# First version of a fused layernorm, grouped-query ALiBi attention and low-rank expert gate kernel, with hand-placed semaphores and a three-slot software pipeline over groups and query blocks

A Trainium2 kernel in raw Bass, reviewed for correctness before it was run.

## The reference

~~~python
import numpy as np
import jax
import jax.numpy as jnp
def _softmax(x, axis=-1):
    return jax.nn.softmax(x, axis=axis)
def _gelu(x):
    return jax.nn.gelu(x, approximate=True)
def _silu(x):
    return jax.nn.silu(x)
def _sigmoid(x):
    return jax.nn.sigmoid(x)
def _layernorm(x, axis=-1, eps=1e-05):
    m = jnp.mean(x, axis=axis, keepdims=True)
    v = jnp.var(x, axis=axis, keepdims=True)
    return (x - m) / jnp.sqrt(v + eps)
def _scatter_add(tgt, idx, src, axis=0):
    return tgt.at[idx].add(src)
def _segment_sum(src, seg, n):
    return jax.ops.segment_sum(src, seg, n)
kernel_name = 'mk_recurrent_d1_jaxref_r8_5989d0'
def setup_inputs(seed: int=0):
    np.random.seed(seed)
    _w = jnp.asarray
    def _L0_attn_setup():
        import jax, jax.numpy as jnp
        import numpy as np
        import math
        B, S, DM = (1, 256, 512)
        H, HKV, HD = (32, 8, 128)
        EPS = 1e-06
        NEG_INF = -1e+30
        def _alibi_slopes(n_heads: int) -> np.ndarray:
            start = 2 ** (-2 ** (-(math.log2(n_heads) - 3)))
            return np.array([start * start ** i for i in range(n_heads)], dtype=np.float32)
        def _rmsnorm(t, w):
            tf = t.astype(jnp.float32)
            inv = jax.lax.rsqrt(jnp.mean(tf * tf, axis=-1, keepdims=True) + EPS)
            return (tf * inv * w).astype(t.dtype)
        key = jax.random.key(seed)
        ks = jax.random.split(key, 5)
        std = 0.02
        return {'x': jax.random.normal(ks[0], (B, S, DM), dtype=jnp.float32), 'Wq': jax.random.normal(ks[1], (H * HD, DM), dtype=jnp.float32) * std, 'Wk': jax.random.normal(ks[2], (HKV * HD, DM), dtype=jnp.float32) * std, 'Wv': jax.random.normal(ks[3], (HKV * HD, DM), dtype=jnp.float32) * std, 'Wo': jax.random.normal(ks[4], (H * HD, DM), dtype=jnp.float32).T * (std / math.sqrt(2 * 32)), 'q_norm_w': jnp.ones((HD,), dtype=jnp.float32), 'k_norm_w': jnp.ones((HD,), dtype=jnp.float32)}
    _L0_attn_in = _L0_attn_setup()
    def _L0_ffn_setup():
        import jax, jax.numpy as jnp
        import numpy as np
        ALPHA = 32
        R = 16
        SCALING = ALPHA / R
        key = jax.random.key(seed)
        k1, k2, k3, k4 = jax.random.split(key, 4)
        B_, S, D = (4, 256, 512)
        H, r, O = (8, R, 512)
        x = jax.random.normal(k1, (B_, S, D), dtype=jnp.float32)
        A = jax.random.normal(k2, (H, r, D), dtype=jnp.float32) * 0.02
        Bm = jax.random.normal(k3, (H, O, r), dtype=jnp.float32) * 0.02
        Wr = jax.random.normal(k4, (H, D), dtype=jnp.float32) * 0.02
        br = jnp.zeros((H,), dtype=jnp.float32)
        return {'x': x, 'A': A, 'B': Bm, 'Wr': Wr, 'br': br}
    _L0_ffn_in = _L0_ffn_setup()
    _d = {'L0_attn_x': _L0_attn_in['x'], 'L0_attn_Wq': _L0_attn_in['Wq'], 'L0_attn_Wk': _L0_attn_in['Wk'], 'L0_attn_Wv': _L0_attn_in['Wv'], 'L0_attn_Wo': _L0_attn_in['Wo'], 'L0_attn_q_norm_w': _L0_attn_in['q_norm_w'], 'L0_attn_k_norm_w': _L0_attn_in['k_norm_w'], 'L0_ffn_A': _L0_ffn_in['A'], 'L0_ffn_B': _L0_ffn_in['B'], 'L0_ffn_Wr': _L0_ffn_in['Wr'], 'L0_ffn_br': _L0_ffn_in['br']}
    _x0 = _d['L0_attn_x']
    _d['L0_attn_x'] = jax.random.normal(jax.random.fold_in(jax.random.key(seed), 1), (2, 512, 512), dtype=_x0.dtype)
    del _x0
    return _d
def reference(L0_attn_x, L0_attn_Wq, L0_attn_Wk, L0_attn_Wv, L0_attn_Wo, L0_attn_q_norm_w, L0_attn_k_norm_w, L0_ffn_A, L0_ffn_B, L0_ffn_Wr, L0_ffn_br):
    def _L0_attn_ref(x, Wq, Wk, Wv, Wo, q_norm_w, k_norm_w):
        import jax, jax.numpy as jnp
        import numpy as np
        import math
        B, S, DM = (1, 256, 512)
        H, HKV, HD = (32, 8, 128)
        EPS = 1e-06
        NEG_INF = -1e+30
        def _alibi_slopes(n_heads: int) -> np.ndarray:
            start = 2 ** (-2 ** (-(math.log2(n_heads) - 3)))
            return np.array([start * start ** i for i in range(n_heads)], dtype=np.float32)
        def _rmsnorm(t, w):
            tf = t.astype(jnp.float32)
            inv = jax.lax.rsqrt(jnp.mean(tf * tf, axis=-1, keepdims=True) + EPS)
            return (tf * inv * w).astype(t.dtype)
        b, s, _ = x.shape
        G = H // HKV
        q = (x @ Wq.T).reshape(b, s, H, HD).transpose(0, 2, 1, 3)
        k = (x @ Wk.T).reshape(b, s, HKV, HD).transpose(0, 2, 1, 3)
        v = (x @ Wv.T).reshape(b, s, HKV, HD).transpose(0, 2, 1, 3)
        q = _rmsnorm(q, q_norm_w)
        k = _rmsnorm(k, k_norm_w)
        qg = q.reshape(b, HKV, G, s, HD)
        scores = jnp.einsum('bkgqd,bksd->bkgqs', qg, k) / math.sqrt(HD)
        slopes = jnp.asarray(_alibi_slopes(H)).reshape(HKV, G)
        pos = jnp.arange(s, dtype=jnp.float32)
        rel = pos[None, :] - pos[:, None]
        bias = jnp.where(rel > 0, NEG_INF, slopes[:, :, None, None] * rel)
        attn = jax.nn.softmax(scores + bias[None], axis=-1)
        out = jnp.einsum('bkgqs,bksd->bkgqd', attn, v)
        out = out.reshape(b, H, s, HD).transpose(0, 2, 1, 3).reshape(b, s, H * HD)
        return out @ Wo.T
    def _L0_ffn_ref(x, A, B, Wr, br):
        import jax, jax.numpy as jnp
        import numpy as np
        ALPHA = 32
        R = 16
        SCALING = ALPHA / R
        H = A.shape[0]
        router_logits = jnp.einsum('bsd,hd->bsh', x, Wr) + br
        scores = H * jax.nn.softmax(router_logits, axis=-1)
        low = jnp.einsum('bsd,hrd->bshr', x, A)
        out = jnp.einsum('bshr,hor,bsh->bso', low, B, scores)
        return SCALING * out
    x = L0_attn_x
    xn = _layernorm(x, axis=-1)
    s = _L0_attn_ref(xn, L0_attn_Wq, L0_attn_Wk, L0_attn_Wv, L0_attn_Wo, L0_attn_q_norm_w, L0_attn_k_norm_w)
    g = _silu(_L0_ffn_ref(xn, L0_ffn_A, L0_ffn_B, L0_ffn_Wr, L0_ffn_br))
    x = x + s * g
    return x
_drawn_inputs = setup_inputs
def setup_inputs(seed=0):
    import zlib
    import numpy as np
    out = dict(_drawn_inputs(seed))
    spreads = {'L0_attn_q_norm_w': (1.0, 0.6), 'L0_attn_k_norm_w': (1.0, 0.6), 'L0_ffn_br': (0.0, 0.8)}
    factors = {'L0_attn_Wq': 8.0,
     'L0_attn_Wk': 8.0,
     'L0_attn_Wv': 8.0,
     'L0_attn_Wo': 8.0,
     'L0_ffn_A': 8.0,
     'L0_ffn_B': 8.0,
     'L0_ffn_Wr': 8.0}
    for name, (base, spread) in spreads.items():
        noise = np.random.default_rng([zlib.crc32(name.encode()), seed]).standard_normal(out[name].shape)
        drawn = base * np.exp(spread * noise) if base else spread * noise
        out[name] = jnp.asarray(drawn.astype(out[name].dtype))
    for name, factor in factors.items():
        out[name] = (out[name] * factor).astype(out[name].dtype)
    return out
~~~

## The kernel

A first version; none has passed the check yet.

The kernel normalises x once, keeps its transpose in SBUF as a high and a low F32R part, and computes the SiLU gate from the routed low-rank experts. It then streams the eight key/value groups: projection for block t+2, q/k transposes for block t+1 and attention for block t share one slot, so PE, ACT, DVE and Pool work at the same time. Near-fp32 accuracy comes from three F32R matmuls per product, except for the scores of each batch's first query block, which are one plain F32 matmul. The ALiBi slope and the 1/sqrt(d) factor are folded into the RMS scale, so that one DVE instruction yields the negated logits and their minimum.

~~~python
from contextlib import ExitStack
import numpy as np
import concourse.bass as bass
from concourse import mybir
F32 = mybir.dt.float32
F32R = mybir.dt.float32r
ALU = mybir.AluOpType
ACT = mybir.ActivationFunctionType
AX = mybir.AxisListType
P = 128
BATCH, SEQ, DM = 2, 512, 512
HEADS, GROUPS, HD = 32, 8, 128
HPG = HEADS // GROUPS
QB = SEQ // P
BLOCKS = BATCH * QB
UNITS = GROUPS * BLOCKS
KC = DM // P
QW = HPG * HD
NORMED = HPG + 1
QK = NORMED * HD
QKV = QK + HD
EXPERTS, RANK = 8, 16
LOW = EXPERTS * RANK
AW = 256
FFN_SCALE = 2.0 * EXPERTS
LN_EPS, RMS_EPS = 1e-5, 1e-6
MASKED = 1e30
HUGE = 3e38
C_IDENT = 0
C_DIST = C_IDENT + P
C_SLOPE = C_DIST + SEQ
C_FACTOR = C_SLOPE + HEADS
C_END = C_FACTOR + GROUPS * NORMED
def constants():
    import math
    start = 2 ** (-2 ** (-(math.log2(HEADS) - 3)))
    slopes = np.array([start * start ** i for i in range(HEADS)], dtype=np.float32)
    c = np.zeros((P, C_END), np.float32)
    c[:, C_IDENT:C_DIST] = np.eye(P)
    d = np.arange(P)[:, None] + (SEQ - P) - np.arange(SEQ)[None, :]
    c[:, C_DIST:C_SLOPE] = np.where(d < 0, MASKED, d)
    c[:, C_SLOPE:C_FACTOR] = slopes
    f = np.ones((GROUPS, NORMED))
    f[:, :HPG] = -1.0 / (slopes.astype(np.float64).reshape(GROUPS, HPG) * math.sqrt(HD))
    c[:, C_FACTOR:] = f.reshape(1, -1)
    return c
def counter(per_unit):
    n = len(per_unit)
    def value(g, t, e):
        return g * sum(per_unit) + (t // n) * sum(per_unit) + sum(per_unit[:t % n]) + e
    return value
ONE = counter([1] * BLOCKS)
TWO = counter([2] * BLOCKS)
PER_HEAD = counter([HPG] * BLOCKS)
PER_KEY_BLOCK = counter([i + 1 for i in range(QB)] * BATCH)
QK_PARTS = counter(([1] + [2] * (QB - 1)) * BATCH)
def keys_of(t):
    return t % QB + 1
def build(nc, x, wqkv, wo, aw, bt, br, qkw, consts, y):
    with ExitStack() as ctx:
        def sb(name, shape, dt=F32):
            return ctx.enter_context(nc.sbuf_tensor(name, [P, *shape], dt))
        def psum(name, shape):
            return ctx.enter_context(nc.psum_tensor(name, [P, *shape], F32))
        def sem(name):
            return ctx.enter_context(nc.semaphore(name))
        cst = sb("cst", [C_END])
        ident = cst[:, C_IDENT:C_DIST]
        qkw_sb = sb("qkw_sb", [2])
        br_sb = sb("br_sb", [EXPERTS])
        x_sb = sb("x_sb", [BLOCKS, DM])
        xt_hi, xt_lo = (sb(f"xt_{p}", [KC, BLOCKS * P], F32R) for p in ("hi", "lo"))
        w_raw = sb("w_raw", [KC, QKV])
        w_hi, w_lo = (sb(f"w_{p}", [KC, QKV], F32R) for p in ("hi", "lo"))
        wo_raw = sb("wo_raw", [HPG, DM])
        wo_hi, wo_lo = (sb(f"wo_{p}", [HPG, DM], F32R) for p in ("hi", "lo"))
        bt_hi, bt_lo = (sb(f"bt_{p}", [DM], F32R) for p in ("hi", "lo"))
        squares = sb("squares", [NORMED, HD])
        qk_norm = sb("qk_norm", [NORMED, HD])
        q_full = sb("q_full", [QW])
        k_full = sb("k_full", [P])
        q_hi, q_lo = (sb(f"q_{p}", [QW], F32R) for p in ("hi", "lo"))
        k_hi, k_lo = (sb(f"k_{p}", [BATCH, SEQ], F32R) for p in ("hi", "lo"))
        v_hi, v_lo = (sb(f"v_{p}", [BATCH, QB, HD], F32R) for p in ("hi", "lo"))
        probs = sb("probs", [HPG, SEQ])
        pt_hi, pt_lo = (sb(f"pt_{p}", [QB, HPG * P], F32R) for p in ("hi", "lo"))
        o_hi, o_lo = (sb(f"o_{p}", [HPG * P], F32R) for p in ("hi", "lo"))
        acc = sb("acc", [BLOCKS, DM])
        gate = sb("gate", [BLOCKS, DM])
        slope = sb("slope", [HPG])
        factor = sb("factor", [NORMED])
        sums = sb("sums", [NORMED])
        mean_sq = sb("mean_sq", [NORMED])
        inv_rms = sb("inv_rms", [NORMED])
        inv = sb("inv", [NORMED])
        minus_half = sb("minus_half", [8])
        neg_max = sb("neg_max", [HPG])
        total = sb("total", [HPG])
        recip = sb("recip", [HPG])
        bn = sb("bn", [BLOCKS, 6])
        moments = sb("moments", [BLOCKS, 2])
        var_eps = sb("var_eps", [BLOCKS])
        rstd = sb("rstd", [BLOCKS])
        logits = sb("logits", [2, EXPERTS])
        logit_max = sb("logit_max", [2])
        route = sb("route", [2, EXPERTS])
        route_sum = sb("route_sum", [2])
        route_inv = sb("route_inv", [2])
        low = probs[:, 0, 0:2 * LOW].rearrange("p (s l) -> p s l", s=2)
        sig = probs[:, 1:3, :]
        aw_raw = sb("aw_raw", [KC, LOW + EXPERTS])
        aw_hi = pt_hi[:, 0:2, :].rearrange("p a (b n) -> p (a b) n", b=2)
        aw_lo = pt_lo[:, 0:2, :].rearrange("p a (b n) -> p (a b) n", b=2)
        lt_hi = pt_hi[:, 2, 0:2 * P].rearrange("p (s n) -> p s n", s=2)
        lt_lo = pt_lo[:, 2, 0:2 * P].rearrange("p (s n) -> p s n", s=2)
        bt_raw = squares[:, 0:HPG, :].rearrange("p a n -> p (a n)")
        qkv_ps = psum("qkv_ps", [2, 512])
        score_ps = psum("score_ps", [2, 512])
        turn_ps = psum("turn_ps", [2, 512])
        mix_ps = psum("mix_ps", [512])
        out_ps = psum("out_ps", [512])
        qkv_flat = qkv_ps[:, :, :].rearrange("p a n -> p (a n)")
        v_ps = qkv_flat[:, QK:QKV]
        gate_ps = [mix_ps, out_ps]
        x_loaded = [sem(f"x_loaded{t}") for t in range(BLOCKS)]
        small_loaded = sem("small_loaded")
        ffn_loaded = sem("ffn_loaded")
        w_loaded = sem("w_loaded")
        wo_loaded = sem("wo_loaded")
        x_again = sem("x_again")
        stored = sem("stored")
        half_set = sem("half_set")
        bn_done = sem("bn_done")
        moments_done = sem("moments_done")
        var_done = sem("var_done")
        rstd_done = sem("rstd_done")
        xn_done = sem("xn_done")
        xt_turned = sem("xt_turned")
        xt_hi_done = sem("xt_hi_done")
        xt_lo_done = sem("xt_lo_done")
        aw_zeroed = sem("aw_zeroed")
        acc_zeroed = sem("acc_zeroed")
        ffn_hi_done = sem("ffn_hi_done")
        ffn_lo_done = sem("ffn_lo_done")
        low_done = sem("low_done")
        logits_done = sem("logits_done")
        logit_max_done = sem("logit_max_done")
        route_done = sem("route_done")
        route_inv_done = sem("route_inv_done")
        route_scaled = sem("route_scaled")
        low_scaled = sem("low_scaled")
        low_turned = sem("low_turned")
        lt_hi_done = sem("lt_hi_done")
        lt_lo_done = sem("lt_lo_done")
        gate_in_done = sem("gate_in_done")
        gate_exp_done = sem("gate_exp_done")
        gate_plus_done = sem("gate_plus_done")
        gate_recip_done = sem("gate_recip_done")
        gate_done = sem("gate_done")
        w_hi_done = sem("w_hi_done")
        w_lo_done = sem("w_lo_done")
        wo_hi_done = sem("wo_hi_done")
        wo_lo_done = sem("wo_lo_done")
        slope_set = sem("slope_set")
        factor_set = sem("factor_set")
        qkv_ready = sem("qkv_ready")
        squares_ready = sem("squares_ready")
        sums_ready = sem("sums_ready")
        mean_sq_ready = sem("mean_sq_ready")
        inv_rms_ready = sem("inv_rms_ready")
        inv_ready = sem("inv_ready")
        qk_norm_ready = sem("qk_norm_ready")
        v_hi_ready = sem("v_hi_ready")
        v_lo_ready = sem("v_lo_ready")
        qk_turned = sem("qk_turned")
        qk_hi_ready = sem("qk_hi_ready")
        qk_lo_ready = sem("qk_lo_ready")
        scores_ready = sem("scores_ready")
        biased_ready = sem("biased_ready")
        exp_ready = sem("exp_ready")
        recip_ready = sem("recip_ready")
        probs_ready = sem("probs_ready")
        probs_turned = sem("probs_turned")
        pt_hi_ready = sem("pt_hi_ready")
        pt_lo_ready = sem("pt_lo_ready")
        mix_ready = sem("mix_ready")
        o_hi_ready = sem("o_hi_ready")
        o_lo_ready = sem("o_lo_ready")
        out_ready = sem("out_ready")
        acc_ready = sem("acc_ready")
        gated_ready = sem("gated_ready")
        y_ready = sem("y_ready")
        def turn_slot(s, n):
            per = [keys_of(i) + 2 for i in range(QB)]
            return (sum(per) * (s // QB) + sum(per[:s % QB]) + n) % 2
        def pipeline(eng, slot):
            for t in (-2, -1, 0):
                slot(0, t, GROUPS)
            with eng.Fori(0, GROUPS - 1) as g:
                for t in range(1, BLOCKS + 1):
                    slot(g, t, GROUPS)
            for t in range(1, BLOCKS + 1):
                slot(GROUPS - 1, t, 1)
        def here(t, left):
            return 0 <= t < BLOCKS * left
        block = ctx.enter_context(nc.Block())
        @block.sync
        def _(sp):
            for t in range(BLOCKS):
                sp.dma_start(x_sb[:, t, :], x[t * P:(t + 1) * P, :]).then_inc(x_loaded[t], 16)
            sp.dma_start(aw_raw[:, :, :].rearrange("p c n -> p (c n)"), aw).then_inc(ffn_loaded, 16)
            sp.dma_start(bt_raw, bt).then_inc(ffn_loaded, 16)
            sp.dma_start(wo_raw[:, :, :].rearrange("p c n -> p (c n)"), wo[0:1].rearrange("a p n -> p (a n)")).then_inc(wo_loaded, 16)
            sp.wait_ge(xt_turned, BLOCKS)
            sp.dma_start(x_sb[:, :, :], x.rearrange("(t p) n -> p t n", p=P)).then_inc(x_again, 16)
            with sp.Fori(0, GROUPS - 1) as g:
                sp.wait_ge(w_lo_done, g * KC + KC)
                sp.dma_start(w_raw[:, :, :].rearrange("p c n -> p (c n)"), wqkv[bass.ds(g + 1, 1)].rearrange("a p n -> p (a n)")).then_inc(w_loaded, 16)
                sp.wait_ge(wo_lo_done, g * HPG + HPG)
                sp.dma_start(wo_raw[:, :, :].rearrange("p c n -> p (c n)"), wo[bass.ds(g + 1, 1)].rearrange("a p n -> p (a n)")).then_inc(wo_loaded, 16)
            for t in range(BLOCKS):
                sp.wait_ge(y_ready, t + 1)
                sp.dma_start(y[t * P:(t + 1) * P, :], acc[:, t, :]).then_inc(stored, 16)
            sp.wait_ge(stored, 16 * BLOCKS)
        @block.gpsimd
        def _(pool):
            nc.gpsimd.memset(minus_half[:, :], -0.5).then_inc(half_set, 1)
            nc.gpsimd.memset(acc[:, :, :], 0.0).then_inc(acc_zeroed, 1)
            pool.wait_ge(half_set, 1)
            pool.wait_ge(var_done, 1)
            nc.gpsimd.tensor_tensor(rstd[:, :], var_eps[:, :], minus_half[:, 0:BLOCKS], ALU.pow).then_inc(rstd_done, 1)
            def slot(g, t, left):
                if here(t + 2, left):
                    pool.wait_ge(mean_sq_ready, ONE(g, t + 2, 1))
                    nc.gpsimd.tensor_tensor(inv_rms[:, :], mean_sq[:, :], minus_half[:, 0:NORMED],
                                            ALU.pow).then_inc(inv_rms_ready, 1)
            pipeline(pool, slot)
        @block.scalar
        def _(act):
            act.dma_start(cst[:, :], consts).then_inc(small_loaded, 16)
            act.dma_start(qkw_sb[:, :], qkw).then_inc(small_loaded, 16)
            act.dma_start(br_sb[:, :], br).then_inc(small_loaded, 16)
            act.dma_start(w_raw[:, :, :].rearrange("p c n -> p (c n)"), wqkv[0:1].rearrange("a p n -> p (a n)")).then_inc(w_loaded, 16)
            def split_w(g, group):
                act.wait_ge(w_loaded, group * 16 + 16)
                for c in range(KC):
                    nc.scalar.activation(w_hi[:, c, :], w_raw[:, c, :], ACT.Copy).then_inc(w_hi_done, 1)
            def split_wo(group):
                act.wait_ge(wo_loaded, group * 16 + 16)
                for h in range(HPG):
                    nc.scalar.activation(wo_hi[:, h, :], wo_raw[:, h, :], ACT.Copy).then_inc(wo_hi_done, 1)
            for t in range(BLOCKS):
                act.wait_ge(xt_turned, t + 1)
                nc.scalar.activation(xt_hi[:, :, t * P:(t + 1) * P],
                                     turn_ps[:, t % 2, :].rearrange("p (c n) -> p c n", c=KC),
                                     ACT.Copy).then_inc(xt_hi_done, 1)
            act.wait_ge(ffn_loaded, 32)
            act.wait_ge(aw_zeroed, 1)
            for c in range(KC):
                nc.scalar.activation(aw_hi[:, c, 0:LOW + EXPERTS], aw_raw[:, c, :], ACT.Copy).then_inc(ffn_hi_done, 1)
            nc.scalar.activation(bt_hi[:, :], bt_raw, ACT.Copy).then_inc(ffn_hi_done, 1)
            split_w(0, 0)
            for t in range(BLOCKS):
                if True:
                    act.wait_ge(logit_max_done, t + 1)
                    nc.scalar.activation(route[:, t % 2, :], logits[:, t % 2, :], ACT.Exp, bias=logit_max[:, t % 2:t % 2 + 1],
                                         accum_out=route_sum[:, t % 2:t % 2 + 1]).then_inc(route_done, 1)
                    act.wait_ge(low_turned, t + 1)
                    nc.scalar.activation(lt_hi[:, t % 2, :], turn_ps[:, t % 2, 0:P], ACT.Copy).then_inc(lt_hi_done, 1)
                    act.wait_ge(gate_in_done, t + 1)
                    nc.scalar.activation(sig[:, t % 2, :], gate_ps[t % 2][:, :], ACT.Exp, scale=-1.0).then_inc(gate_exp_done, 1)
            def slot(g, t, left):
                i = t % QB
                n = keys_of(t) * P
                if here(t, left):
                    for h in range(HPG):
                        act.wait_ge(biased_ready, PER_HEAD(g, t, h + 1))
                        nc.scalar.activation(probs[:, h, 0:n], probs[:, h, 0:n], ACT.Exp, bias=neg_max[:, h:h + 1],
                                             scale=-1.0, accum_out=total[:, h:h + 1]).then_inc(exp_ready, 1)
                if here(t + 1, left):
                    u, b, ui = t + 1, (t + 1) // QB % BATCH, (t + 1) % QB
                    if ui > 0:
                        act.wait_ge(qk_turned, TWO(g, u, 1))
                        nc.scalar.activation(q_hi[:, :], turn_ps[:, turn_slot(t, 0), :], ACT.Copy,
                                             scale=qkw_sb[:, 0:1]).then_inc(qk_hi_ready, 1)
                    act.wait_ge(qk_turned, TWO(g, u, 2))
                    nc.scalar.activation(k_hi[:, b, ui * P:(ui + 1) * P], turn_ps[:, turn_slot(t, 1), 0:P], ACT.Copy,
                                         scale=qkw_sb[:, 1:2]).then_inc(qk_hi_ready, 1)
                def turned_hi(j):
                    act.wait_ge(probs_turned, PER_KEY_BLOCK(g, t, j + 1))
                    nc.scalar.activation(pt_hi[:, j, :], turn_ps[:, turn_slot(t, 2 + j), :], ACT.Copy).then_inc(pt_hi_ready, 1)
                if here(t, left):
                    for j in range(min(2, i + 1)):
                        turned_hi(j)
                if here(t + 2, left):
                    u, b, ui = t + 2, (t + 2) // QB % BATCH, (t + 2) % QB
                    act.wait_ge(qkv_ready, ONE(g, u, 1))
                    nc.scalar.activation(squares[:, :, :].rearrange("p h d -> p (h d)"), qkv_flat[:, 0:QK],
                                         ACT.Square).then_inc(squares_ready, 1)
                    nc.scalar.activation(v_hi[:, b, ui, :], v_ps, ACT.Copy).then_inc(v_hi_ready, 1)
                if here(t, left):
                    for j in range(2, i + 1):
                        turned_hi(j)
                if t % BLOCKS == BLOCKS - 3 and here(t + 3, left):
                    split_w(g, g + 1)
                if here(t, left):
                    act.wait_ge(mix_ready, ONE(g, t, 1))
                    nc.scalar.activation(o_hi[:, :], mix_ps[:, :], ACT.Copy).then_inc(o_hi_ready, 1)
                if t % BLOCKS == 0 and here(t, left):
                    if t > 0:
                        act.wait_ge(out_ready, ONE(g, t - 1, 1))
                    split_wo(g + t // BLOCKS)
            pipeline(act, slot)
        @block.vector
        def _(dve):
            for t in range(BLOCKS):
                dve.wait_ge(x_loaded[t], 16)
                nc.vector.bn_stats(bn[:, t, :], x_sb[:, t, :]).then_inc(bn_done, 1)
            for t in range(BLOCKS):
                dve.wait_ge(bn_done, t + 1)
                nc.vector.bn_aggr(moments[:, t, :], bn[:, t, :]).then_inc(moments_done, 1)
            dve.wait_ge(moments_done, BLOCKS)
            nc.vector.tensor_scalar(var_eps[:, :], moments[:, :, 1], LN_EPS, None, ALU.add).then_inc(var_done, 1)
            nc.vector.memset(pt_hi[:, 0:2, :].bitcast(F32), 0.0)
            nc.vector.memset(pt_lo[:, 0:2, :].bitcast(F32), 0.0).then_inc(aw_zeroed, 1)
            dve.wait_ge(rstd_done, 1)
            for t in range(BLOCKS):
                nc.vector.tensor_scalar(x_sb[:, t, :], x_sb[:, t, :], moments[:, t, 0:1], rstd[:, t:t + 1],
                                        ALU.subtract, ALU.mult).then_inc(xn_done, 1)
            for t in range(BLOCKS):
                dve.wait_ge(xt_hi_done, t + 1)
                blk = xt_hi[:, :, t * P:(t + 1) * P]
                nc.vector.tensor_tensor(xt_lo[:, :, t * P:(t + 1) * P],
                                        turn_ps[:, t % 2, :].rearrange("p (c n) -> p c n", c=KC),
                                        blk.bitcast(F32), ALU.subtract).then_inc(xt_lo_done, 1)
            for c in range(KC):
                dve.wait_ge(ffn_hi_done, c + 1)
                nc.vector.tensor_tensor(aw_lo[:, c, 0:LOW + EXPERTS], aw_raw[:, c, :], aw_hi[:, c, 0:LOW + EXPERTS].bitcast(F32),
                                        ALU.subtract).then_inc(ffn_lo_done, 1)
            dve.wait_ge(ffn_hi_done, KC + 1)
            nc.vector.tensor_tensor(bt_lo[:, :], bt_raw, bt_hi[:, :].bitcast(F32), ALU.subtract).then_inc(ffn_lo_done, 1)
            def split_w(group):
                for c in range(KC):
                    dve.wait_ge(w_hi_done, group * KC + (c + 1))
                    nc.vector.tensor_tensor(w_lo[:, c, :], w_raw[:, c, :], w_hi[:, c, :].bitcast(F32),
                                            ALU.subtract).then_inc(w_lo_done, 1)
            def split_wo(group):
                for h in range(HPG):
                    dve.wait_ge(wo_hi_done, group * HPG + (h + 1))
                    nc.vector.tensor_tensor(wo_lo[:, h, :], wo_raw[:, h, :], wo_hi[:, h, :].bitcast(F32),
                                            ALU.subtract).then_inc(wo_lo_done, 1)
            split_w(0)
            dve.wait_ge(small_loaded, 48)
            for t in range(BLOCKS):
                s = t % 2
                dve.wait_ge(low_done, t + 1)
                nc.vector.tensor_tensor(logits[:, s, :], score_ps[:, s, LOW:LOW + EXPERTS], br_sb[:, :], ALU.add).then_inc(logits_done, 1)
                dve.wait_ge(logits_done, t + 1)
                nc.vector.tensor_reduce(logit_max[:, s:s + 1], logits[:, s, :], AX.X, ALU.max, negate=True).then_inc(logit_max_done, 1)
                dve.wait_ge(route_done, t + 1)
                nc.vector.reciprocal(route_inv[:, s:s + 1], route_sum[:, s:s + 1]).then_inc(route_inv_done, 1)
                dve.wait_ge(route_inv_done, t + 1)
                nc.vector.tensor_scalar(route[:, s, :], route[:, s, :], route_inv[:, s:s + 1], FFN_SCALE, ALU.mult, ALU.mult).then_inc(route_scaled, 1)
                dve.wait_ge(route_scaled, t + 1)
                nc.vector.tensor_tensor(low[:, s, :].rearrange("p (e r) -> p e r", e=EXPERTS),
                                        score_ps[:, s, 0:LOW].rearrange("p (e r) -> p e r", e=EXPERTS),
                                        route[:, s, :].unsqueeze(2).broadcast_to([P, EXPERTS, RANK]), ALU.mult).then_inc(low_scaled, 1)
                dve.wait_ge(lt_hi_done, t + 1)
                nc.vector.tensor_tensor(lt_lo[:, s, :], turn_ps[:, s, 0:P], lt_hi[:, s, :].bitcast(F32), ALU.subtract).then_inc(lt_lo_done, 1)
                dve.wait_ge(gate_exp_done, t + 1)
                nc.vector.tensor_scalar(sig[:, s, :], sig[:, s, :], 1.0, None, ALU.add).then_inc(gate_plus_done, 1)
                dve.wait_ge(gate_plus_done, t + 1)
                nc.vector.reciprocal(sig[:, s, :], sig[:, s, :]).then_inc(gate_recip_done, 1)
                dve.wait_ge(gate_recip_done, t + 1)
                nc.vector.tensor_tensor(gate[:, t, :], gate_ps[s][:, :], sig[:, s, :], ALU.mult).then_inc(gate_done, 1)
            def slot(g, t, left):
                i = t % QB
                n = keys_of(t) * P
                if t % BLOCKS == 0 and here(t, left):
                    if t > 0:
                        dve.wait_ge(biased_ready, PER_HEAD(g, t, 0))
                    col = (g + t // BLOCKS) * HPG
                    nc.vector.tensor_copy(slope[:, :], cst[:, bass.ds(col + C_SLOPE, HPG)]).then_inc(slope_set, 1)
                    dve.wait_ge(slope_set, g + t // BLOCKS + 1)
                if here(t, left):
                    for h in range(HPG):
                        dve.wait_ge(scores_ready, PER_HEAD(g, t, h + 1))
                        dve.wait_ge(slope_set, 1)
                        first = SEQ - n
                        nc.vector.tensor_tensor_reduce(
                            probs[:, h, 0:n], score_ps[:, h % 2, 0:n], cst[:, C_DIST + first:C_DIST + SEQ],
                            slope[:, h:h + 1], HUGE, ALU.add, ALU.min, neg_max[:, h:h + 1]).then_inc(biased_ready, 1)
                    for h in range(0, HPG, 2):
                        dve.wait_ge(exp_ready, PER_HEAD(g, t, h + 2))
                        nc.vector.reciprocal(recip[:, h:h + 2], total[:, h:h + 2]).then_inc(recip_ready, 1)
                        dve.wait_ge(recip_ready, TWO(g, t, h // 2 + 1))
                        for hh in (h, h + 1):
                            nc.vector.tensor_scalar(probs[:, hh, 0:n], probs[:, hh, 0:n], recip[:, hh:hh + 1], None,
                                                    ALU.mult).then_inc(probs_ready, 1)
                if here(t + 1, left):
                    u, b, ui = t + 1, (t + 1) // QB % BATCH, (t + 1) % QB
                    ks = slice(ui * P, (ui + 1) * P)
                    q_ps, k_ps = turn_ps[:, turn_slot(t, 0), :], turn_ps[:, turn_slot(t, 1), 0:P]
                    if ui > 0:
                        dve.wait_ge(qk_hi_ready, QK_PARTS(g, u, 1))
                        nc.vector.scalar_tensor_tensor(out=q_lo[:, :], in0=q_ps, scalar=qkw_sb[:, 0:1], in1=q_hi[:, :].bitcast(F32),
                                                       op0=ALU.mult, op1=ALU.subtract).then_inc(qk_lo_ready, 1)
                    else:
                        dve.wait_ge(qk_turned, TWO(g, u, 1))
                        nc.vector.tensor_scalar(q_full[:, :], q_ps, qkw_sb[:, 0:1], None, ALU.mult).then_inc(qk_lo_ready, 1)
                    dve.wait_ge(qk_hi_ready, QK_PARTS(g, u, 2 if ui > 0 else 1))
                    if ui == 0:
                        nc.vector.tensor_scalar(k_full[:, :], k_ps, qkw_sb[:, 1:2], None, ALU.mult)
                    nc.vector.scalar_tensor_tensor(out=k_lo[:, b, ks], in0=k_ps, scalar=qkw_sb[:, 1:2], in1=k_hi[:, b, ks].bitcast(F32),
                                                   op0=ALU.mult, op1=ALU.subtract).then_inc(qk_lo_ready, 1)
                def turned_lo(j):
                    dve.wait_ge(pt_hi_ready, PER_KEY_BLOCK(g, t, j + 1))
                    nc.vector.tensor_tensor(pt_lo[:, j, :], turn_ps[:, turn_slot(t, 2 + j), :], pt_hi[:, j, :].bitcast(F32),
                                            ALU.subtract).then_inc(pt_lo_ready, 1)
                if here(t, left):
                    for j in range(min(2, i + 1)):
                        turned_lo(j)
                if here(t + 2, left):
                    u, b, ui = t + 2, (t + 2) // QB % BATCH, (t + 2) % QB
                    if u % BLOCKS == 0:
                        if u > 0:
                            dve.wait_ge(inv_ready, ONE(g, u, 0))
                        col = (g + u // BLOCKS) * NORMED
                        nc.vector.tensor_copy(factor[:, :], cst[:, bass.ds(col + C_FACTOR, NORMED)]).then_inc(factor_set, 1)
                    dve.wait_ge(squares_ready, ONE(g, u, 1))
                    nc.vector.tensor_reduce(sums[:, :], squares[:, :, :], AX.X, ALU.add).then_inc(sums_ready, 1)
                    dve.wait_ge(sums_ready, ONE(g, u, 1))
                    nc.vector.tensor_scalar(mean_sq[:, :], sums[:, :], 1.0 / HD, RMS_EPS, ALU.mult, ALU.add).then_inc(mean_sq_ready, 1)
                    dve.wait_ge(v_hi_ready, ONE(g, u, 1))
                    nc.vector.tensor_tensor(v_lo[:, b, ui, :], v_ps, v_hi[:, b, ui, :].bitcast(F32), ALU.subtract).then_inc(v_lo_ready, 1)
                if here(t, left) and i >= 2:
                    turned_lo(2)
                if here(t + 2, left):
                    dve.wait_ge(inv_rms_ready, ONE(g, u, 1))
                    dve.wait_ge(factor_set, g + u // BLOCKS + 1)
                    nc.vector.tensor_tensor(inv[:, :], inv_rms[:, :], factor[:, :], ALU.mult).then_inc(inv_ready, 1)
                    dve.wait_ge(inv_ready, ONE(g, u, 1))
                    nc.vector.tensor_tensor(qk_norm[:, :, :], qkv_flat[:, 0:QK].rearrange("p (h d) -> p h d", h=NORMED),
                                            inv[:, :].unsqueeze(2).broadcast_to([P, NORMED, HD]), ALU.mult).then_inc(qk_norm_ready, 1)
                if here(t, left) and i >= 3:
                    turned_lo(3)
                if t % BLOCKS == BLOCKS - 3 and here(t + 3, left):
                    split_w(g + 1)
                if here(t - 1, left):
                    add_out(g, t - 1, left)
                if here(t, left):
                    dve.wait_ge(o_hi_ready, ONE(g, t, 1))
                    nc.vector.tensor_tensor(o_lo[:, :], mix_ps[:, :], o_hi[:, :].bitcast(F32), ALU.subtract).then_inc(o_lo_ready, 1)
                if t % BLOCKS == 0 and here(t, left):
                    split_wo(g + t // BLOCKS)
            def add_out(g, t, left):
                m = t % BLOCKS
                dve.wait_ge(out_ready, ONE(g, t, 1))
                nc.vector.tensor_tensor(acc[:, m, :], out_ps[:, :], acc[:, m, :], ALU.add).then_inc(acc_ready, 1)
                if left == 1:
                    dve.wait_ge(acc_ready, ONE(g, t, 1))
                    nc.vector.tensor_tensor(acc[:, m, :], acc[:, m, :], gate[:, m, :], ALU.mult).then_inc(gated_ready, 1)
                    dve.wait_ge(gated_ready, m + 1)
                    nc.vector.tensor_tensor(acc[:, m, :], acc[:, m, :], x_sb[:, m, :], ALU.add).then_inc(y_ready, 1)
            dve.wait_ge(acc_zeroed, 1)
            dve.wait_ge(x_again, 16)
            pipeline(dve, slot)
        @block.tensor
        def _(pe):
            def three(out, a_hi, a_lo, b_hi, b_lo, start, stop):
                pe.matmul(out, a_hi, b_hi, start=start, stop=False)
                pe.matmul(out, a_hi, b_lo, start=False, stop=False)
                return pe.matmul(out, a_lo, b_hi, start=False, stop=stop)
            def project(g, t):
                m = t % BLOCKS
                rows = slice(m * P, (m + 1) * P)
                if t > 0:
                    pe.wait_ge(qk_norm_ready, ONE(g, t - 1, 1))
                    pe.wait_ge(v_lo_ready, ONE(g, t - 1, 1))
                for c in range(KC):
                    if m == 0:
                        pe.wait_ge(w_lo_done, (g + t // BLOCKS) * KC + (c + 1))
                    for bank, lo, hi in ((0, 0, QW), (1, QW, QKV)):
                        last = three(qkv_ps[:, bank, 0:hi - lo], xt_hi[:, c, rows], xt_lo[:, c, rows],
                                     w_hi[:, c, lo:hi], w_lo[:, c, lo:hi], c == 0, c == KC - 1)
                last.then_inc(qkv_ready, 1)
            pe.wait_ge(small_loaded, 48)
            for t in range(BLOCKS):
                pe.wait_ge(xn_done, t + 1)
                if t >= 2:
                    pe.wait_ge(xt_lo_done, t - 1)
                for c in range(KC):
                    tr = pe.transpose(turn_ps[:, t % 2, c * P:(c + 1) * P], x_sb[:, t, c * P:(c + 1) * P], ident)
                tr.then_inc(xt_turned, 1)
            pe.wait_ge(ffn_lo_done, KC + 1)
            pe.wait_ge(xt_lo_done, BLOCKS)
            for t in range(BLOCKS):
                s = t % 2
                if t >= 2:
                    pe.wait_ge(low_scaled, t - 1)
                for c in range(KC):
                    last = three(score_ps[:, s, 0:AW], xt_hi[:, c, t * P:(t + 1) * P], xt_lo[:, c, t * P:(t + 1) * P],
                                 aw_hi[:, c, :], aw_lo[:, c, :], c == 0, c == KC - 1)
                last.then_inc(low_done, 1)
                pe.wait_ge(low_scaled, t + 1)
                if t >= 2:
                    pe.wait_ge(lt_lo_done, t - 1)
                pe.transpose(turn_ps[:, s, 0:P], low[:, s, :], ident).then_inc(low_turned, 1)
                pe.wait_ge(lt_lo_done, t + 1)
                if t >= 2:
                    pe.wait_ge(gate_done, t - 1)
                three(gate_ps[s][:, :], lt_hi[:, s, :], lt_lo[:, s, :], bt_hi[:, :], bt_lo[:, :], True, True).then_inc(gate_in_done, 1)
            pe.wait_ge(gate_done, BLOCKS)
            def slot(g, t, left):
                i, b = t % QB, t // QB % BATCH
                n = keys_of(t) * P
                if here(t, left):
                    pe.wait_ge(qk_lo_ready, TWO(g, t, 2))
                    for h in range(HPG):
                        if t > 0 or h >= 2:
                            pe.wait_ge(biased_ready, PER_HEAD(g, t, h - 1))
                        hs = slice(h * HD, (h + 1) * HD)
                        out = score_ps[:, h % 2, 0:n]
                        if i == 0:
                            last = pe.matmul(out, q_full[:, hs], k_full[:, :], start=True, stop=True)
                        else:
                            last = three(out, q_hi[:, hs], q_lo[:, hs], k_hi[:, b, 0:n], k_lo[:, b, 0:n], True, True)
                        last.then_inc(scores_ready, 1)
                if here(t + 1, left):
                    u = t + 1
                    pe.wait_ge(qk_norm_ready, ONE(g, u, 1))
                    if t > 0:
                        if (t - 1) % QB == 0:
                            pe.wait_ge(qk_lo_ready, TWO(g, t, 2))
                        pe.wait_ge(pt_lo_ready, PER_KEY_BLOCK(g, t, 0))
                    for h in range(HPG):
                        tr = pe.transpose(turn_ps[:, turn_slot(t, 0), h * P:(h + 1) * P], qk_norm[:, h, :], ident)
                    tr.then_inc(qk_turned, 1)
                    pe.transpose(turn_ps[:, turn_slot(t, 1), 0:P], qk_norm[:, HPG, :], ident).then_inc(qk_turned, 1)
                if here(t + 2, left):
                    project(g, t + 2)
                def turn_probs(j):
                    if j >= 2:
                        pe.wait_ge(pt_lo_ready, PER_KEY_BLOCK(g, t, j - 1))
                    elif here(t + 1, left):
                        pe.wait_ge(qk_lo_ready, TWO(g, t + 1, j + 1))
                    else:
                        pe.wait_ge(pt_lo_ready, PER_KEY_BLOCK(g, t, 0))
                    if j == 0:
                        pe.wait_ge(probs_ready, PER_HEAD(g, t, HPG))
                    for h in range(HPG):
                        tr = pe.transpose(turn_ps[:, turn_slot(t, 2 + j), h * P:(h + 1) * P], probs[:, h, j * P:(j + 1) * P], ident)
                    tr.then_inc(probs_turned, 1)
                def mix(j):
                    pe.wait_ge(pt_lo_ready, PER_KEY_BLOCK(g, t, j + 1))
                    if j == 0:
                        pe.wait_ge(v_lo_ready, ONE(g, t, 1))
                        if t > 0:
                            pe.wait_ge(o_lo_ready, ONE(g, t - 1, 1))
                    last = three(mix_ps[:, :], v_hi[:, b, j, :], v_lo[:, b, j, :], pt_hi[:, j, :], pt_lo[:, j, :], j == 0, j == i)
                    if j == i:
                        last.then_inc(mix_ready, 1)
                def out(half):
                    if t == 0:
                        return
                    if half == 0:
                        pe.wait_ge(o_lo_ready, ONE(g, t - 1, 1))
                        pe.wait_ge(acc_ready, ONE(g, t - 2, 1))
                        if (t - 1) % BLOCKS == 0:
                            pe.wait_ge(wo_lo_done, (g + (t - 1) // BLOCKS) * HPG + HPG)
                    for h in range(half * 2, half * 2 + 2):
                        hs = slice(h * P, (h + 1) * P)
                        last = three(out_ps[:, :], o_hi[:, hs], o_lo[:, hs], wo_hi[:, h, :], wo_lo[:, h, :], h == 0, h == HPG - 1)
                    if half == 1:
                        last.then_inc(out_ready, 1)
                if here(t, left):
                    turn_probs(0)
                    if i >= 1:
                        turn_probs(1)
                    out(0)
                    if i >= 1:
                        mix(0)
                    for j in range(2, i + 1):
                        turn_probs(j)
                        if j < i:
                            mix(j - 1)
                    out(1)
                    for j in range(max(i - 1, 0) if i >= 1 else 0, i + 1):
                        if i >= 1 and j == 0:
                            continue
                        mix(j)
                elif here(t - 1, left):
                    out(0)
                    out(1)
            pipeline(pe, slot)
def kernel(L0_attn_x, L0_attn_Wq, L0_attn_Wk, L0_attn_Wv, L0_attn_Wo, L0_attn_q_norm_w, L0_attn_k_norm_w,
           L0_ffn_A, L0_ffn_B, L0_ffn_Wr, L0_ffn_br):
    import concourse.bacc as bacc
    from concourse.bass_utils import run_bass_kernel_spmd
    def by_group(w, heads):
        return np.asarray(w).reshape(GROUPS, heads * HD, KC, P).transpose(0, 3, 2, 1)
    wqkv = np.concatenate([by_group(L0_attn_Wq, HPG), by_group(L0_attn_Wk, 1), by_group(L0_attn_Wv, 1)], axis=3)
    wo = np.asarray(L0_attn_Wo).reshape(DM, GROUPS, HPG, HD).transpose(1, 3, 2, 0)
    aw = np.concatenate([np.asarray(L0_ffn_A).reshape(LOW, DM), np.asarray(L0_ffn_Wr)], axis=0)
    aw = aw.reshape(LOW + EXPERTS, KC, P).transpose(2, 1, 0)
    arrays = {
        "x": np.asarray(L0_attn_x).reshape(BLOCKS * P, DM),
        "wqkv": wqkv.reshape(GROUPS, P, KC * QKV),
        "wo": wo.reshape(GROUPS, P, HPG * DM),
        "aw": aw.reshape(P, KC * (LOW + EXPERTS)),
        "bt": np.asarray(L0_ffn_B).transpose(0, 2, 1).reshape(LOW, DM),
        "br": np.broadcast_to(np.asarray(L0_ffn_br), (P, EXPERTS)),
        "qkw": np.stack([np.asarray(L0_attn_q_norm_w), np.asarray(L0_attn_k_norm_w)], axis=1),
        "consts": constants(),
    }
    arrays = {name: np.ascontiguousarray(a) for name, a in arrays.items()}
    nc = bacc.Bacc("TRN2", target_bir_lowering=False, num_devices=1)
    args = [nc.dram_tensor(name, a.shape, mybir.dt.from_np(a.dtype), kind="ExternalInput").ap() for name, a in arrays.items()]
    y = nc.dram_tensor("y", (BLOCKS * P, DM), F32, kind="ExternalOutput").ap()
    build(nc, *args, y)
    r = run_bass_kernel_spmd(nc, [arrays], core_ids=[0])
    return r.results[0]["y"].reshape(BATCH, SEQ, DM)
~~~

## The check

The check is the build for the chip, then a run in the instruction-level simulator with its race detector on. The run must end, and the outputs must be finite and agree with the reference within bounds. The ways it can end:

A. it passes
B. a data race: two accesses to the same memory (SBUF, PSUM or DRAM) that nothing orders, a PSUM bank conflict among them
C. a semaphore race: a wait that different increments can meet, or an increment or clear that is not ordered with a wait and can change what the wait sees
D. deadlock or hang: instructions wait on each other for ever, whether the build finds the cycle, the simulator stops, or the run times out
E. NaN or inf turns up in an output or on the way
F. wrong values: finite, but they differ from the reference by more than the check allows
G. a read of memory that was never written or still holds another tile's data, or an access out of bounds
H. the build refuses the kernel: no space, an operand or instruction that the hardware rules do not allow, or a check of the builder such as low-precision accumulation
I. the chip stops the program with an error

## The review, before the run

**Space.** The large SBUF tensors total about 209,350 bytes per partition and the small ones about 900. That is under the roughly 208 KiB the Trainium skill's SBUF page leaves usable. PSUM is 2+2+2+1+1 = 8 banks. There are about 75 semaphores.

**turn_ps.** Slot t uses i+3 turns (3, 4, 5, 6, so 18 per batch and 36 per group). Parity therefore survives the `Fori`.
- `turn_probs(0)` and `turn_probs(1)` wait for `qk_lo_ready` 1 and 2 of t+1, the last readers of the q and k banks.
- j≥2 waits for `PER_KEY_BLOCK(g, t, j - 1)`, the turn two before it.
- The next q/k turn waits for all earlier `pt_lo_ready`.
- ACT reads a bank before DVE, through the `*_hi` semaphores, except the q bank of each batch's first block, which ACT does not read, so the two never share a bank.

**Other banks.**
- score_ps: `PER_HEAD(g, t, h - 1)` is exactly the head two back.
- qkv_ps: `project` waits for `qk_norm_ready` and `v_lo_ready` of the previous unit.
- mix_ps waits for `o_lo_ready`.
- out_ps waits for `acc_ready` of t-2. At g=0, t=1 this evaluates to -8+7+1 = 0, which is harmless.
- Accumulation groups that interleave lie in different banks.

**Weights.** `split_w` in slot 5 follows ACT's wait on `qkv_ready` for unit 7, the last reader of the old w_hi. `split_wo` in slot 8 waits for `out_ready` of unit 7. SP reloads w_raw and wo_raw only after the DVE low splits. Each reload is issued after the previous DMA's 16 was waited for, so no two DMAs on `w_loaded` or `wo_loaded` overlap.

**k, v and aliases.** k and v are not doubled across groups, but the other batch always runs between the last read and the overwrite. low and sig (probs), aw and lt (pt), and bt_raw (squares) are dead before reuse: PE has passed `ffn_lo_done` and `gate_done`, and later writers follow PE. The first pt_hi memset has no increment; the following memset on the same engine carries it, and DVE completes in order.

**Same-engine reads.** sums, mean_sq, inv, recip, slope, factor, gated and the final acc chain each have their own wait. acc from eight units back is ordered through PE's `acc_ready` wait and `out_ready`.

**Deadlock.** One slot was walked with i=3. PE's `out(1)` needs only DVE results that precede `add_out`. `mix(2)` and `mix(3)` need `turned_lo`, which precede `add_out`. The t=8 epilogue runs only `out` and `add_out`. SP's waits alternate in the order in which the splits happen.

**Maths.** q carries -1/(slope·sqrt(128)), so (score + dist)·slope is the negated logit. Its minimum is -max, and `scale=-1.0` restores the sign. The distance window gives 128·i + p - key. Masked entries stay finite near 1e30·slope. FFN_SCALE = 16 matches 2·8. The wqkv, wo, aw and bt layouts match the reference. aw columns 136 to 255 are zeroed before PE reads 256.

**Least trusted place.** This is `nc.scalar.activation(sig[:, t % 2, :], gate_ps[t % 2][:, :], ACT.Exp, scale=-1.0)`. The low values have std near 0.16·sqrt(512) = 3.6. One expert contributes about 4·3.6·0.16 = 2.3, times up to 16, so the gate input has std near 30. Values below -88 occur and exp overflows to inf. Then 1 + inf stays inf, its reciprocal is 0 and the product is -0, which agrees with SiLU. The output is finite; only a checker that refuses inf in intermediates would object.

**Next.** Build rules are the second doubt. They cover the F32 memset into F32R matmul operands, `tensor_tensor_reduce` with a per-partition slope and a min accumulator, and `ALU.pow` in a Pool `tensor_tensor`. Nothing in the code shows that any of these is refused.

Chances: A 47%, B 7%, C 3%, D 4%, E 16%, F 6%, G 2%, H 14%, I 1%.

Forecast: A

## The result

The version produced NaN or inf.

~~~text
NonfiniteError: dt.float32@mix_ps_set:[[512, 128], [1, 512]]_acted has 1866 nonfinite elements, 2.8472900390625%
~~~

## The repair

A later version passed the same check. Against the failing version:

~~~diff
--- before.py
+++ after.py
@@ -26,6 +26,7 @@
 LN_EPS, RMS_EPS = 1e-5, 1e-6
 MASKED = 1e30
 HUGE = 3e38
+EXP_FLOOR = -87.0
 C_IDENT = 0
 C_DIST = C_IDENT + P
 C_SLOPE = C_DIST + SEQ
@@ -153,6 +154,7 @@
         lt_hi_done = sem("lt_hi_done")
         lt_lo_done = sem("lt_lo_done")
         gate_in_done = sem("gate_in_done")
+        gate_in_capped = sem("gate_in_capped")
         gate_exp_done = sem("gate_exp_done")
         gate_plus_done = sem("gate_plus_done")
         gate_recip_done = sem("gate_recip_done")
@@ -176,6 +178,7 @@
         qk_hi_ready = sem("qk_hi_ready")
         qk_lo_ready = sem("qk_lo_ready")
         scores_ready = sem("scores_ready")
+        scores_taken = sem("scores_taken")
         biased_ready = sem("biased_ready")
         exp_ready = sem("exp_ready")
         recip_ready = sem("recip_ready")
@@ -267,8 +270,8 @@
                                          accum_out=route_sum[:, t % 2:t % 2 + 1]).then_inc(route_done, 1)
                     act.wait_ge(low_turned, t + 1)
                     nc.scalar.activation(lt_hi[:, t % 2, :], turn_ps[:, t % 2, 0:P], ACT.Copy).then_inc(lt_hi_done, 1)
-                    act.wait_ge(gate_in_done, t + 1)
-                    nc.scalar.activation(sig[:, t % 2, :], gate_ps[t % 2][:, :], ACT.Exp, scale=-1.0).then_inc(gate_exp_done, 1)
+                    act.wait_ge(gate_in_capped, t + 1)
+                    nc.scalar.activation(sig[:, t % 2, :], sig[:, t % 2, :], ACT.Exp, scale=-1.0).then_inc(gate_exp_done, 1)
             def slot(g, t, left):
                 i = t % QB
                 n = keys_of(t) * P
@@ -367,6 +370,8 @@
                                         route[:, s, :].unsqueeze(2).broadcast_to([P, EXPERTS, RANK]), ALU.mult).then_inc(low_scaled, 1)
                 dve.wait_ge(lt_hi_done, t + 1)
                 nc.vector.tensor_tensor(lt_lo[:, s, :], turn_ps[:, s, 0:P], lt_hi[:, s, :].bitcast(F32), ALU.subtract).then_inc(lt_lo_done, 1)
+                dve.wait_ge(gate_in_done, t + 1)
+                nc.vector.tensor_scalar(sig[:, s, :], gate_ps[s][:, :], EXP_FLOOR, None, ALU.max).then_inc(gate_in_capped, 1)
                 dve.wait_ge(gate_exp_done, t + 1)
                 nc.vector.tensor_scalar(sig[:, s, :], sig[:, s, :], 1.0, None, ALU.add).then_inc(gate_plus_done, 1)
                 dve.wait_ge(gate_plus_done, t + 1)
@@ -385,7 +390,7 @@
                 if here(t, left):
                     for h in range(HPG):
                         dve.wait_ge(scores_ready, PER_HEAD(g, t, h + 1))
-                        dve.wait_ge(slope_set, 1)
+                        dve.sem_inc(scores_taken, 1)
                         first = SEQ - n
                         nc.vector.tensor_tensor_reduce(
                             probs[:, h, 0:n], score_ps[:, h % 2, 0:n], cst[:, C_DIST + first:C_DIST + SEQ],
~~~

## Which parts matter

Each of these was run through the same check:

- only the part of the repair at lines 29 to 29 (from `C_IDENT = 0`) of the failing version: produced NaN or inf, as before
- only the part of the repair at lines 156 to 156 (from `gate_exp_done = sem("gate_exp_done")`) of the failing version: produced NaN or inf, as before
- only the part of the repair at lines 179 to 179 (from `biased_ready = sem("biased_ready")`) of the failing version: produced NaN or inf, as before
- the repair without its part at lines 270 to 271 (from `act.wait_ge(gate_in_done, t + 1)`) of the failing version: produced NaN or inf, as before
- the repair without its part at lines 370 to 370 (from `dve.wait_ge(gate_exp_done, t + 1)`) of the failing version: deadlocked ("DeadlockException: Deadlock detected! / simulate(): machine quiescent with 64 timeline(s) still parked — deadlock: /   core 0 I-115: parked on SemWait { wait: SyncWait { sync_type: semaphore, id: 152, ant_name: Some("mean_sq_ready"), wait_mode: sem_ge_imm, wait_value: Some(1), wait_reg: None }, receive_overhead_ns: 35 }")
- the repair without its part at lines 388 to 388 (from `dve.wait_ge(slope_set, 1)`) of the failing version: passed the check

## Why

The fault is the SiLU gate. Its sigmoid is built as 1/(1+exp(-x)) with no bound on x: `nc.scalar.activation(sig[:, t % 2, :], gate_ps[t % 2][:, :], ACT.Exp, scale=-1.0)`. An fp32 exp overflows once its argument passes about 88.72, so every gate input below about -88.72 gives inf.

Such inputs occur. A, B and Wr each have std 0.02·8 = 0.16. With x, A and B taken as independent, a low value then has std 0.16·sqrt(512) ≈ 3.6, and one expert's sum over 16 ranks has std 4·3.6·0.16 ≈ 2.3. `FFN_SCALE` is 16, so x has std up to about 37 when the router is peaked.

The message fits this line. It names `mix_ps` as read by an activation, with shape 128 by 512. 1866 of 65536 elements is the printed 2.847 percent. `gate_ps = [mix_ps, out_ps]` is indexed by `t % 2`, so a gate trip that uses mix_ps has even t. The message does not say which one.

ACT reads mix_ps in one other place, the Copy into `o_hi`, and the repair does not touch it. The other Exp calls are bounded: the router adds a negated maximum, and attention adds `neg_max` under `scale=-1.0`, so their arguments do not exceed zero.

The repair puts `nc.vector.tensor_scalar(sig[:, s, :], gate_ps[s][:, :], EXP_FLOOR, None, ALU.max)` on DVE after `gate_in_done`. ACT then waits for `gate_in_capped` and takes Exp from `sig`. The largest exponential is e^87 ≈ 6e37, which is finite. Its reciprocal is about 1.6e-38. The final product still uses the uncapped x from `gate_ps`, so a strongly negative gate comes out near -1e-36, which is zero for this result. The inf is really removed; the check is not merely silenced.

The runs of parts agree:
- Without the changed ACT lines, the non-finite value comes back.
- The declarations alone (`EXP_FLOOR`, `gate_in_capped`, `scores_taken`) change nothing. The first two are needed only as names.
- Without the DVE cap, the kernel deadlocks. In code order ACT stops in the gate loop at `act.wait_ge(gate_in_capped, t + 1)` with t=0, and nothing increments that semaphore. DVE stops in its own gate loop at `dve.wait_ge(gate_exp_done, t + 1)`, whose increment sits on the ACT instruction behind that wait. DVE's `mean_sq_ready` increment comes later, in the pipeline, so the printed waiter, Pool's first slot, is downstream. This follows from leaving half of the repair out; it is no second fault of the failing version.
- Keeping `dve.wait_ge(slope_set, 1)` still passes. Its replacement by `dve.sem_inc(scores_taken, 1)` has nothing to do with the fault.

Two things are not settled. A Gaussian of std 37 puts only about 0.8 percent below -88.7, against the printed 2.85. A and the redrawn x come from keys derived from the same seed key, but nothing shown says whether their draws are related. It is also not run whether the failing version's final output would have agreed, had the inf been let through to the reciprocal.

## On a chip

For this fault, the runs show only the simulator stopping on the non-finite intermediate. If exp saturates to inf and the reciprocal of inf is 0, the gate becomes -0 and the output is right. The ScalarE page of the Trainium skill says only in general terms that exp overflows far positive and that out-of-range inputs are clamped, and no page says what VectorE's reciprocal makes of inf, so harm on a chip is not settled.

## The review in hindsight

The review named the cause and chose another letter. It quoted the failing line as the least trusted place, put the gate input's std near 30 and wrote "Values below -88 occur and exp overflows to inf." That was the whole fault.

The step that went wrong is "The output is finite; only a checker that refuses inf in intermediates would object." It judged the kernel by its last tensor. The category for NaN or inf also covers a value "on the way", so an overflow held to be certain should have decided the forecast. Instead it got 16 percent against 47 for a pass.

The finite output was itself assumed. "its reciprocal is 0" rests on no line of code and no page, and the product -0 depends on it.

The code offered a contrast as well. Both softmaxes pass a negated maximum through `bias=` to Exp, while the gate passes only `scale=-1.0`, and nothing between `gate_ps` and that instruction bounds x.

The semaphore, bank and reuse closings are consistent with the later version, which passed with those parts unchanged apart from the gate's new semaphore and the replaced in-loop `slope_set` wait. The build doubts about `ALU.pow`, the F32 memset and `tensor_tensor_reduce` did not come true either: the failing version built and ran into the gate.

## What to carry to other kernels

For every Exp, bound the largest argument from the input scales, and look for a subtracted maximum or a clamp ahead of it. A sigmoid written as 1/(1+exp(-x)) overflows fp32 below about x = -88.7 even where the final product would be harmless, and this check stops at the inf. When a clamp is added on another engine, its instruction and the new wait belong together: here the wait without the clamp deadlocked.
